# A change to a kernel

A Trainium2 kernel in raw Bass. Each change is traced through the code before it is run; then its result is given, and at the end why.

## The inputs

The reference program's inputs, by name, type and shape:

~~~text
x: float32 [16, 512, 128]
adj: float32 [512, 512]
L0_gnn_w1_loop: float32 [128, 128]
L0_gnn_w1_neigh: float32 [128, 128]
L0_gnn_b1: float32 [128]
L0_gnn_w2_loop: float32 [128, 128]
L0_gnn_w2_neigh: float32 [128, 128]
L0_gnn_b2: float32 [128]
L0_ffn_router_w1: float32 [128, 64]
L0_ffn_router_b1: float32 [64]
L0_ffn_router_w2: float32 [64, 6]
L0_ffn_router_b2: float32 [6]
L0_ffn_expert_w1: float32 [6, 128, 128]
L0_ffn_expert_b1: float32 [6, 128]
L0_ffn_expert_w2: float32 [6, 128, 128]
L0_ffn_expert_b2: float32 [6, 128]
L0_ffn_expert_w3: float32 [6, 128, 128]
L0_ffn_expert_b3: float32 [6, 128]
L1_gnn_node_vec1: float32 [512, 10]
L1_gnn_node_vec2: float32 [10, 512]
L1_gnn_W: float32 [896, 128]
L1_gnn_b: float32 [128]
L1_ffn_Wr: float32 [128, 8]
L1_ffn_br: float32 [8]
L1_ffn_ln_g: float32 [8, 128]
L1_ffn_ln_b: float32 [8, 128]
L1_ffn_W1: float32 [8, 128, 512]
L1_ffn_b1: float32 [8, 512]
L1_ffn_W2: float32 [8, 512, 128]
L1_ffn_b2: float32 [8, 128]
~~~

## The kernel

This version passes the check below. Parts that the changes do not touch are left out, as marked.

~~~python
from contextlib import ExitStack
import concourse.bass as bass
from concourse import mybir
P = 128
F32 = mybir.dt.float32
U32 = mybir.dt.uint32
I32 = mybir.dt.int32
ALU = mybir.AluOpType
ACT = mybir.ActivationFunctionType
AX = mybir.AxisListType
LN_EPS = 1e-5
PAD_LOGIT = -1e30
SPLIT = 8
GAP = 2
class Steps:
    def __init__(self, eng, sem):
        self.eng, self.sem, self.n = eng, sem, 0
    def add(self, ins):
        ins.then_inc(self.sem, 1)
        self.n += 1
    def wait(self):
        self.eng.wait_ge(self.sem, self.n)
    def clear(self):
        if self.n:
            self.wait()
        self.eng.sem_clear(self.sem)
        self.n = 0
def program(nc, x, adjT, w1_loop, w1_neigh, b1, w2_loop, w2_neigh, b2, rw1, rb1, rw2, rb2, ew1, eb1, ew2, eb2,
            ew3, eb3, nv1T, nv2, gW, gb, Wr, br, lngT, lnbT, W1, b1T, W2, b2e, out):
    B, N, D = x.shape
    T = B * N
    NT = N // P
    G = T // N
    GW = NT * D
    EB = ew1.shape[0]
    RH = rw1.shape[1]
    ED = W1.shape[0]
# ... lines 38 to 41 left out
    PARTS = ((0, SPLIT), (SPLIT, G))
    BLK = 256
    BT = BLK // P
    NBS = [((g1 - g0) * N * 2 + ED * (BLK - 1)) // BLK for g0, g1 in PARTS]
    NB_ALL = sum(NBS)
    MT = max(g1 - g0 for g0, g1 in PARTS) * NT
# ... lines 48 to 52 left out
    with ctx:
# ... lines 54 to 73 left out
        xs = sb("xs", [P, G * GW])
        big = sb("big", [P, G * GW])
# ... lines 76 to 94 left out
        gW_sb = sb("gW_sb", [P, 7, D])
        gb_bc = sb("gb_bc", [P, NT, D])
        Wr_sb = sb("Wr_sb", [P, ED])
        br_bc = sb("br_bc", [P, NT, ED])
# ... lines 99 to 104 left out
        ident = sb("ident", [P, P])
# ... lines 106 to 109 left out
        s1_bc = sb("s1_bc", [P, N])
        s2_bc = sb("s2_bc", [P, N])
        a1_bc = sb("a1_bc", [P, N])
        a2_bc = sb("a2_bc", [P, N])
# ... lines 114 to 118 left out
        ft = [sb(f"ft{k}", [P, NT, D]) for k in range(4)]
        fT = [sb(f"fT{k}", [P, 2 * N if k == 0 else N]) for k in range(3)]
# ... lines 121 to 124 left out
        work = sb("work", [P, 4 * N])
        uT, fTA = carve(work, (2, N), (2, N))
        xst, seen, tot, cum = carve(work, (2, NT, D), (ED * MT,), (ED * MT,), (ED * MT,))
        hT = sb("hT", [P, 2, HC, N])
# ... lines 129 to 134 stand in the diff
        ix = [sb(f"ix{k}", [P, NT, 8], U32) for k in range(2)]
        ixf = [sb(f"ixf{k}", [P, 2, NT]) for k in range(2)]
        oh = sb("oh", [P, 2, NT, 8])
        dl = sb("dl", [P, NT, 8])
# ... lines 139 to 141 left out
        ohD = sb("ohD", [P, 2, ED, G * NT])
        wD = sb("wD", [P, 2, G * NT])
        gapD = sb("gapD", [P, G * NT])
        slot = sb("slot", [P, 2, G * NT], U32)
        tri = sb("tri", [P, P])
        onesr = sb("onesr", [P, ED * MT])
        cnt = sb("cnt", [P, 6, ED])
        cnti = sb("cnti", [P, 2, ED], I32)
        iotab = sb("iotab", [1, NB_ALL])
        blkc = sb("blkc", [1, NB_ALL, ED - 1])
        blkf = sb("blkf", [1, NB_ALL])
        blk_e = sb("blk_e", [1, NB_ALL], I32)
# ... lines 154 to 156 left out
        W1s, W2s, xb, xT, yb = carve(big[:, 0:SPLIT * GW], (2, H + HC), (2, H + D), (2, BT, D), (2, BLK), (2, BT, D))
        yg = carve(big[:, SPLIT * GW:], (2, NT, D), (2, NT, D))
        cT = sb("cT", [8, N])
        bank = [ps(f"bank{k}", [P, 512]) for k in range(8)]
# ... lines 161 to 173 left out
        ln_f = [sem(f"ln_f{k}") for k in range(4)]
        turned = [sem(f"turned{k}") for k in range(4)]
        turned_sb = [sem(f"turned_sb{k}") for k in range(4)]
        aln_stats, aln_rstd, aln_f = sem("aln_stats"), sem("aln_rstd"), sem("aln_f")
        a_fp, a_fT, a_up, a_uT, a_hp, a_h, a_gp, a_g, a_z, a_zfree = [
            sem("a_" + s) for s in "fp fT up uT hp h gp g z zfree".split()]
        b_rp, b_rh, b_lp, b_lfree, b_hp, b_h, b_op, b_ofree, b_c, b_cp, b_cT, b_bias, b_biasfree, b_ask, b_exp = [
            sem("b_" + s) for s in "rp rh lp lfree hp h op ofree c cp cT bias biasfree ask exp".split()]
        c_fs, c_p, c_b = [sem("c_" + s) for s in "fs p b".split()]
        d_lp, d_exp = [sem("d_" + s) for s in "lp exp".split()]
        x_done = sem("x_done")
        slots_set = sem("slots_set")
        seen_ready, ranks_p, routed = sem("seen_ready"), sem("ranks_p"), sem("routed")
# ... lines 187 to 200 left out
        loads = [
# ... lines 202 to 207 left out
            (gW_sb[:, :, :], gW.rearrange("(k p) n -> p k n", p=P)),
            (gb_bc[:, :, :], gb),
            (Wr_sb[:, :], Wr), (br_bc[:, :, :], br),
# ... lines 211 to 214 left out
            (W2b[:, :, H:H + D], b2e),
        ]
        W_FIRST = 16 * len(first_loads)
        W_IN = 16 * len(loads)
        HID = [(1, 0), (1, 1), (2, 0), (1, 2), (2, 1), (1, 3), (2, 2), (1, 4), (2, 3), (1, 5), (2, 4), (2, 5)]
        NH = len(HID)
# ... lines 221 to 226 stand in the diff
        def grp(t, g, w=GW):
            return t[:, bass.ds(g * w, w)]
        def pipeline(eng, body, steps=None, at_route=None, after=None):
            def loop(a, b, part):
                if a < b:
                    if steps:
                        steps.clear()
                    with eng.Fori(a, b) as n:
                        body(n, True, True, 2, part)
                        if steps:
                            steps.clear()
            body(-1, False, False, 2, 0)
            if after:
                after(-1)
            body(0, True, False, 2, 0)
            if after:
# ... lines 243 to 256 stand in the diff
            sp.dma_start(nv2_sb, nv2).then_inc(nv_in, 16)
            def load_x(q):
                sp.dma_start(xs_v[:, QB * q:QB * q + QB], xr[:, QB * q:QB * q + QB]).then_inc(x_in[q], 16)
            load_x(0)
            for dst, src in first_loads:
                sp.dma_start(dst, src).then_inc(w_first, 16)
            for q in range(1, 4):
                load_x(q)
            for dst, src in loads:
                sp.dma_start(dst, src).then_inc(w_in, 16)
            x_rows = x.rearrange("b n d -> (b n) d").rearrange("(p r) d -> p (r d)", p=P)
            for part, nb in enumerate(NBS):
                rows = nb * BLK // P
                Xi = Xd[part].rearrange("(p r) d -> p (r d)", p=P)
                for r in range(0, rows, G * NT):
                    k = min(G * NT, rows - r)
                    sp.dma_start(Xi[:, r * D:(r + k) * D], x_rows[:, 0:k * D]).then_inc(slots_set, 16)
            def rows_of(slots, j, part):
                return slots[part][bass.ds((j - sum(NBS[:part])) * BLK, BLK), :].rearrange("(t p) d -> p t d", p=P)
# ... lines 276 to 286 left out
            cut = NBS[0]
# ... lines 288 to 311 left out
            with sp.Fori(0, G) as g:
                sp.wait_ge(x_done, g + 1)
                sp.dma_start(out[bass.ds(g, 1)].rearrange("b (c p) d -> p (b c) d", p=P),
                             grp(xs, g).rearrange("p (c d) -> p c d", c=NT)).then_inc(x_out, 16)
            sp.wait_ge(x_out, 16 * G)
        @block.gpsimd
        def _(pool):
# ... lines 319 to 323 left out
            for k in range(2):
                pool.memset(lg[k][:, :, :], PAD_LOGIT).then_inc(consts, 1)
            pool.memset(onesr[:, :], 1.0).then_inc(consts, 1)
# ... lines 327 to 337 left out
            step.clear()
            with pool.Fori(0, B // QB) as q:
# ... lines 340 to 343 left out
                step.clear()
            def rstd(k, n):
                pool.wait_ge(ln_stats[k], n)
                step.add(pool.tensor_tensor(ve[k][:, :], mv[k][:, :, 1], eps[:, 0:NT], ALU.add))
                step.wait()
                pool.tensor_tensor(rs[k][:, :], ve[k][:, :], neg_half[:, 0:NT], ALU.pow).then_inc(ln_rstd[k], 1)
            def stage(m, k, turn):
                if not (isinstance(turn, int) and turn == 0):
                    pool.wait_ge(scattered[k], turn * PER_SCATTER)
                pool.tensor_copy(xst[:, k, :, :].rearrange("p c d -> p (c d)"), grp(big, m)).then_inc(staged, 1)
                pool.wait_ge(staged, m + 1)
                step.add(pool.tensor_copy(ist[:, k, :, :], slot[:, :, bass.ds(m * NT, NT)]))
                step.wait()
            def send(k, part, tiles):
                for c in tiles:
                    for j in range(2):
# ... lines 360 to 373 stand in the diff
                if part == 1:
                    if isinstance(n, int) and n == SPLIT + 1:
                        pool.wait_ge(slots_set, 16 * FILLS)
                        pool.wait_ge(routed, 1)
                    m = n - (SPLIT + 1)
                    stage(m, 0, m)
                    send(0, 0, range(0, NT // 2))
                if nxt == 2:
                    rstd(0, n + 3)
                if prev:
                    rstd(2, n)
                    rstd(3, n)
                if cur:
                    rstd(1, n + 1)
                if part == 1:
                    send(0, 0, range(NT // 2, NT))
            def after(n):
                if n == 0:
                    pool.wait_ge(factors, 1)
                    pool.wait_ge(offset_p, 1)
# ... lines 394 to 399 stand in the diff
                send(k, 1, range(NT))
            step.clear()
            with pool.Fori(1, (G - SPLIT) // 2) as i:
                for k in range(2):
                    stage(i * 2 + (SPLIT + k), k, i + (SPLIT if k == 0 else 0))
                    send(k, 1, range(NT))
                step.clear()
            def gather(m, k, turn, part):
                if not (isinstance(turn, int) and turn == 0):
                    pool.wait_ge(g_used, m - 1)
                step.add(pool.tensor_copy(igt[:, k, :, :], slot[:, :, bass.ds(m * NT, NT)]))
                step.wait()
                for c in range(NT):
                    for j in range(2):
                        pool.indirect_dma_start(yg[k][:, j, c, :], None, Yd[part][:, :],
                                                bass.IndirectOffsetOnAxis(ap=igt[:, k, j, c:c + 1], axis=0)
                                                ).then_inc(gathered[k], 16)
            for part, (g0, g1) in enumerate(PARTS):
                done = sum(NBS[:part + 1])
# ... lines 419 to 430 left out
        def _(pe):
            mm = pe.matmul
            pe.wait_ge(consts, 10)
            pe.wait_ge(nv_in, 32)
            for c in range(NT):
                mm(bank[4 + c][:, :], nv1T_sb[:, c * P:(c + 1) * P], nv2_sb, start=True, stop=True).then_inc(scores_p, 1)
# ... lines 437 to 441 left out
            def first_layer(q, half, i):
                f = fA[:, half]
                done = q * QB
                def turn(b):
                    if b == 0:
                        pe.wait_ge(aln_f, q + 1)
                    if b > 0:
                        pe.wait_ge(a_fT, done + b)
                    for c in range(NT):
                        ins = pe.transpose(bank[0][:, c * P:(c + 1) * P], f[:, b, c * D:(c + 1) * D], ident[:, :])
                    ins.then_inc(a_fp, 1)
# ... lines 453 to 459 left out
                def hidden(b):
                    pe.wait_ge(a_fT, done + b + 1)
                    pe.wait_ge(a_uT, done + b + 1)
                    if b > 0:
                        pe.wait_ge(a_h, done + b)
                    mm(bank[2][:, :], wA[:, 0, :], fTA[:, b % 2, :], start=True, stop=False)
                    mm(bank[2][:, :], wA[:, 1, :], uT[:, b % 2, :], start=False, stop=True).then_inc(a_hp, 1)
# ... lines 467 to 479 left out
                turn(2)
                hidden(1)
                second(0)
                neigh(2)
                turn(3)
                hidden(2)
# ... lines 486 to 488 left out
                hidden(3)
                second(3)
                pe.wait_ge(a_g, done + QB)
                for c in range(NT):
                    pe.wait_ge(a_zfree, q * NT + (c + 1))
                    z = bank[4 + c % 2]
                    for m in range(NT):
                        mm(z[:, :], adjT_sb[:, m, c * P:(c + 1) * P], gA[:, m, :, :], start=(m == 0), stop=(m == NT - 1))
                    for b in range(QB):
                        ins = mm(z[:, b * D:(b + 1) * D], h1A[:, b, c * P:(c + 1) * P], wA[:, 2, :],
                                 start=False, stop=True, skip_group_check=True)
                    ins.then_inc(a_z, 1)
# ... lines 501 to 513 stand in the diff
                    pe.wait_ge(b_h, n * NH + (HID.index((1, e)) + 1))
                if not (isinstance(n, int) and n == 0 and j < 2):
                    pe.wait_ge(b_h, n * NH + (j - 1))
                w, f = (ew1_sb, fT0(n)) if layer == 1 else (ew2_sb, h1T[:, e % 2, :])
                mm(bank[3 + j % 2][:, :], w[:, e, :], f, start=True, stop=True).then_inc(b_hp, 1)
            def outp(n, e):
# ... lines 520 to 522 left out
                for c in range(NT):
                    ins = mm(bank[5 + e % 2][:, c * D:(c + 1) * D], h2T[:, e % 2, c * P:(c + 1) * P], ew3_sb[:, e, :],
                             start=True, stop=True)
                ins.then_inc(b_op, 1)
            def ranks(part):
                g0, g1 = PARTS[part]
                w = ED * NT * (g1 - g0)
                pe.wait_ge(seen_ready, part + 1)
                mm(bank[7][:, 0:w], tri[:, :], seen[:, 0:w], start=True, stop=True)
                mm(bank[7][:, w:2 * w], ones[:, :], seen[:, 0:w], start=True, stop=True,
                   skip_group_check=True).then_inc(ranks_p, 1)
            def body(n, cur, prev, nxt, part):
                if cur:
# ... lines 536 to 544 left out
                    for c in range(NT):
                        ins = pe.transpose(bank[1][0:8, c * P:(c + 1) * P], cB[:, c, :], ident[:, :])
                    ins.then_inc(b_cp, 1)
                    outp(n, 0)
                if prev:
                    turn(1, n)
                if cur:
                    hid(n, 6)
                    pe.wait_ge(b_cT, n + 1)
                    for c in range(NT):
                        ins = mm(bank[1][:, c * D:(c + 1) * D], cT[0:EB, c * P:(c + 1) * P], eb3_sb[:, :],
# ... lines 556 to 558 left out
                if nxt:
                    turn(0, n + 2, (turned_sb[1], n) if prev else None)
# ... lines 561 to 563 left out
                    outp(n, 2)
                if nxt:
                    pe.wait_ge(turned_sb[0], n + 2)
                    if cur:
# ... lines 568 to 582 stand in the diff
                        ins = mm(bank[2][:, c * EB:(c + 1) * EB], rhT[:, c * P:(c + 1) * P], rw2_sb[:, :],
                                 start=True, stop=True)
                    ins.then_inc(b_lp, 1)
                if cur:
                    hid(n, 9)
                    hid(n, 10)
                    outp(n, 3)
                    hid(n, 11)
                if prev:
                    turn(2, n, (turned_sb[0], n + 2) if nxt else (turned_sb[1], n))
# ... lines 593 to 603 stand in the diff
            for c in range(NT):
                ins = mm(bank[7][:, c * P:(c + 1) * P], ones[:, :], dia[:, c, :], start=True, stop=True)
            ins.then_inc(soft_sums_p, 1)
            pe.wait_ge(a_zfree, G + 2)
            pe.wait_ge(w_in, W_IN)
            for e in range(ED):
                for c in range(HC):
                    k = e * HC + c
                    ins = mm(bank[5][:, k:k + 1], W1b[:, e, c * P:(c + 1) * P], lnbT_sb[:, e:e + 1],
# ... lines 613 to 619 stand in the diff
                    pe.wait_ge(e_xT, j)
                for t in range(BT):
                    ins = pe.transpose(bank[0][:, t * P:(t + 1) * P], xb[:, par, t, :], ident[:, :])
                ins.then_inc(e_tp, 1)
            def hidden(j, par):
                pe.wait_ge(e_xT, j + 1)
                pe.wait_ge(e_w1, j + 1)
                if not (isinstance(j, int) and j < 2):
                    pe.wait_ge(e_h, j * HC - HC)
                for c in range(HC):
                    z = bank[1 + 2 * par + c // 2]
                    ins = mm(z[:, (c % 2) * BLK:(c % 2 + 1) * BLK], W1s[:, par, c * P:(c + 1) * P], xT[:, par, :],
                             start=True, stop=True)
                    if c % 2:
                        ins.then_inc(e_hp, 1)
            def outer(j, par):
                pe.wait_ge(e_h, j * HC + HC)
                pe.wait_ge(e_w2, j + 1)
                if not (isinstance(j, int) and j < 2):
                    pe.wait_ge(e_y, j - 1)
                for t in range(BT):
                    for k in range(HC):
                        ins = mm(bank[5 + par][:, t * D:(t + 1) * D], hT[:, par, k, t * P:(t + 1) * P],
                                 W2s[:, par, k * D:(k + 1) * D], start=(k == 0), stop=(k == HC - 1))
                ins.then_inc(e_yp, 1)
            turn_block(0, 0)
            hidden(0, 0)
            turn_block(1, 1)
# ... lines 648 to 654 stand in the diff
                    outer(i * 2 + (par - 1), 1 - par)
            j = NB_ALL - 2
            hidden(j, 0)
            turn_block(j + 1, 1)
            outer(j - 1, 1)
            hidden(j + 1, 1)
            outer(j, 0)
            outer(j + 1, 1)
        @block.scalar
        def _(act):
# ... lines 665 to 668 left out
            for c in range(NT):
                act.wait_ge(scores_max, c + 1)
                act.activation(adp[:, c, :], adp[:, c, :], ACT.Exp, bias=adm[:, 0, c:c + 1]).then_inc(scores_exp, 1)
            act.wait_ge(w_first, W_FIRST)
            def first_layer(q):
# ... lines 674 to 682 left out
                def relu(b):
                    act.wait_ge(a_hp, done + b + 1)
                    act.activation(h1A[:, b, :], bank[2][:, :], ACT.Relu, bias=b1_sb[:, :]).then_inc(a_h, 1)
# ... lines 686 to 706 left out
            def turned_copy(k, n, dst):
                act.wait_ge(turned[k], n)
                act.copy(dst, bank[0][:, :]).then_inc(turned_sb[k], 1)
            def hid(n, j):
# ... lines 711 to 716 left out
                dst, b = (h1T, eb1_sb) if layer == 1 else (h2T, eb2_sb)
                act.activation(dst[:, e % 2, :], bank[3 + j % 2][:, :], ACT.Relu, bias=b[:, e:e + 1]).then_inc(b_h, 1)
            def body(n, cur, prev, nxt, part):
                if cur:
                    hid(n, 0)
                    hid(n, 1)
                    hid(n, 2)
                    hid(n, 3)
                    hid(n, 4)
                    hid(n, 5)
                    act.wait_ge(b_cp, n + 1)
                    act.copy(cT[:, :], bank[1][0:8, :]).then_inc(b_cT, 1)
                if prev:
                    turned_copy(1, n, fT[1][:, :])
                if cur:
                    hid(n, 6)
                if nxt:
                    turned_copy(0, n + 2, fT0(n + 1))
                if cur:
                    hid(n, 7)
                    hid(n, 8)
                if nxt:
                    act.wait_ge(b_rp, n + 2)
                    act.activation(rhT[:, :], bank[1][0:RH, :], ACT.Relu, bias=rb1_sb[:, :]).then_inc(b_rh, 1)
                if cur:
                    hid(n, 9)
                if nxt:
                    act.wait_ge(b_ask, n * 2 + 3)
                    act.activation(ex[:, :, :], dl[:, :, :], ACT.Exp).then_inc(b_exp, 1)
                if cur:
                    hid(n, 10)
                    hid(n, 11)
                if nxt:
                    act.wait_ge(b_ask, n * 2 + 4)
                    act.activation(wt[:, 4, :], wt[:, 3, :], ACT.Exp).then_inc(b_exp, 1)
                if prev:
# ... lines 753 to 760 stand in the diff
                        act.wait_ge(e_hp, j * 2 + (c // 2 + 1))
                    if c == 0 and not (isinstance(j, int) and j < 2):
# ... lines 763 to 771 stand in the diff
        def _(dve):
            step = Steps(dve, dve_step)
            def dep(ins):
                step.add(ins)
                step.wait()
            dve.sem_inc(a_zfree, 2)
            dve.wait_ge(consts, 10)
            for c in range(NT):
                dve.wait_ge(scores_relu, c + 1)
                dve.tensor_reduce(adm[:, 0, c:c + 1], adp[:, c, :], AX.X, ALU.max, negate=True).then_inc(scores_max, 1)
            def softmax_sums():
                for c in range(NT):
                    dve.wait_ge(scores_exp, c + 1)
                    step.add(dve.tensor_reduce(adm[:, 1, c:c + 1], adp[:, c, :], AX.X, ALU.add))
                step.wait()
                dep(dve.reciprocal(adm[:, 2, :], adm[:, 1, :]))
                for c in range(NT):
                    step.add(dve.tensor_scalar(adp[:, c, :], adp[:, c, :], adm[:, 2, c:c + 1], None, ALU.mult))
                step.wait()
                for c in range(NT):
                    step.add(dve.tensor_reduce(adm[:, 3, c:c + 1], adp[:, c, :], AX.X, ALU.add))
# ... lines 793 to 796 left out
                dve.sem_inc(scores_dia, 1)
# ... lines 798 to 800 left out
            def after(n):
                if n == -1:
# ... lines 803 to 807 left out
                    dve.sem_inc(factors, 1)
# ... lines 809 to 827 left out
            def residual(q):
                half = (q % 2) * (QB * GW)
                for c in range(NT):
# ... lines 831 to 836 left out
                    dve.sem_inc(a_zfree, 1)
# ... lines 838 to 850 left out
            with dve.Fori(0, AQ - 1) as q:
# ... lines 852 to 854 left out
                step.clear()
# ... lines 856 to 858 left out
            dep(dve.tensor_tensor(b1_of, b1_of, bank[5][:, 0:ED * HC].rearrange("p (e c) -> p e c", e=ED), ALU.add))
            def stats(k, g, src=None):
                for c in range(NT):
                    step.add(dve.bn_stats(st[k][:, c, :], src[:, c, :] if src is not None
                                          else xs[:, bass.ds(g * GW + c * D, D)]))
                step.wait()
                for c in range(NT):
                    ins = dve.bn_aggr(mv[k][:, c, :], st[k][:, c, :])
                    if c < NT - 1:
                        step.add(ins)
                ins.then_inc(ln_stats[k], 1)
            def apply(k, n, g, src=None, dst=None):
                dve.wait_ge(ln_rstd[k], n)
                for c in range(NT):
                    ins = dve.tensor_scalar(ft[k][:, c, :] if dst is None else big[:, bass.ds(g * GW + c * D, D)],
                                            src[:, c, :] if src is not None else xs[:, bass.ds(g * GW + c * D, D)],
                                            mv[k][:, c, 0:1], rs[k][:, c:c + 1], ALU.subtract, ALU.mult)
# ... lines 876 to 883 stand in the diff
                step.wait()
                for c in range(NT):
                    step.add(dve.max_index(ix[k][:, c, :], mx[k][:, c, :], lg[k][:, c, :]))
                step.wait()
                dep(dve.tensor_copy(ixf[k][:, :, :], ix[k][:, :, 0:2].rearrange("p c j -> p j c")))
                for j in range(2):
                    step.add(dve.tensor_tensor(dst[j], iota8[:, :, :],
                                               ixf[k][:, j, :].unsqueeze(2).broadcast_to([P, NT, 8]), ALU.is_equal))
                step.wait()
            def mix(dst, a, b):
                for j, w in ((0, a), (1, b)):
                    step.add(dve.tensor_tensor(oh[:, j, :, :], oh[:, j, :, :],
                                               w.unsqueeze(2).broadcast_to([P, NT, 8]), ALU.mult))
                step.wait()
                return dve.tensor_tensor(dst, oh[:, 0, :, :], oh[:, 1, :, :], ALU.add)
            def route_b1(n):
                dve.wait_ge(b_lp, n + 1)
                top2(0, EB, rb2_bc, [oh[:, j, :, :] for j in range(2)])
                step.add(dve.tensor_tensor(dl[:, :, :], lg[0][:, :, :],
                                           mx[0][:, :, 0:1].broadcast_to([P, NT, 8]), ALU.subtract))
                step.wait()
                dve.sem_inc(b_ask, 1)
            def route_b2(n):
# ... lines 907 to 911 left out
                dep(dve.tensor_reduce(w[:, 2, :], dl[:, :, :], AX.X, ALU.add))
                dep(dve.tensor_tensor(w[:, 2, :], w[:, 2, :], w[:, 1, :], ALU.mult))
                step.add(dve.tensor_tensor(w[:, 3, :], w[:, 2, :], w[:, 1, :], ALU.subtract))
                step.wait()
                dve.sem_inc(b_ask, 1)
            def route_b3(n):
# ... lines 918 to 920 left out
                dep(dve.reciprocal(w[:, 6, :], w[:, 5, :]))
                dep(dve.tensor_tensor(w[:, 7, :], w[:, 4, :], w[:, 6, :], ALU.mult))
            def route_b4(n):
# ... lines 924 to 927 left out
                dve.sem_inc(b_c, 1)
            def combine(n, e):
                dve.wait_ge(b_op, n * EB + (e + 1))
                for c in range(NT):
                    xc = xs[:, bass.ds(n * GW + c * D, D)]
                    step.add(dve.scalar_tensor_tensor(out=xc, in0=bank[5 + e % 2][:, c * D:(c + 1) * D],
# ... lines 934 to 939 stand in the diff
                    combine(n, 0)
                if cur:
                    dve.wait_ge(b_bias, n + 1)
                    xg = grp(xs, n)
                    dep(dve.tensor_tensor(xg, xg, bank[1][:, :], ALU.add))
                    dve.sem_inc(b_biasfree, 1)
                if cur:
                    combine(n, 1)
                if cur:
                    combine(n, 2)
# ... lines 950 to 960 stand in the diff
                    apply(2, n, m)
                if nxt:
                    route_b2(n + 1)
                if cur:
                    combine(n, 3)
                if prev:
                    dve.wait_ge(ln_f[2], n)
                    stats(3, m, ft[2])
                if nxt:
                    route_b3(n + 1)
                if nxt == 2:
                    apply(0, n + 3, n + 2)
# ... lines 973 to 976 left out
                if cur:
                    stats(1, n)
                if nxt:
                    route_b4(n + 1)
                if cur:
                    apply(1, n + 1, n)
# ... lines 983 to 1032 stand in the diff
            def weights1(j, par, e):
                if not (isinstance(j, int) and j < 2):
                    dve.wait_ge(e_h, j * HC - HC)
                dve.tensor_copy(W1s[:, par, :], W1b[:, bass.ds(e, 1), :].rearrange("p a n -> p (a n)")).then_inc(e_w1, 1)
            def weights2(j, par, e):
# ... lines 1038 to 1040 left out
                dve.tensor_copy(W2s[:, par, :], W2b[:, bass.ds(e, 1), :].rearrange("p a n -> p (a n)")).then_inc(e_w2, 1)
# ... lines 1042 to 1044 left out
            def results(j, par):
# ... lines 1046 to 1048 left out
                dve.tensor_tensor(yb[:, par, :, :], bank[5 + par][:, 0:BT * D].rearrange("p (t d) -> p t d", t=BT),
                                  W2s[:, par, H:H + D].unsqueeze(1).broadcast_to([P, BT, D]), ALU.add).then_inc(e_y, 1)
            def block(j, par):
                inputs(j + 1, 1 - par)
                e = expert(j + 1)
                weights1(j + 1, 1 - par, e)
                results(j - 1, 1 - par)
                weights2(j + 1, 1 - par, e)
            def combine_last(m, k, turn):
                dve.wait_ge(gathered[k], turn * (16 * 2 * NT) + 16 * 2 * NT)
                dep(dve.tensor_copy(wc[:, :, :], wD[:, :, bass.ds(m * NT, NT)]))
                for j in range(2):
                    for c in range(NT):
                        xc = xs[:, bass.ds(m * GW + c * D, D)]
                        step.add(dve.scalar_tensor_tensor(out=xc, in0=yg[k][:, j, c, :], scalar=wc[:, j, c:c + 1],
                                                          in1=xc, op0=ALU.mult, op1=ALU.add))
# ... lines 1065 to 1070 stand in the diff
            for j in range(2):
                e = expert(j)
                weights1(j, j, e)
                weights2(j, j, e)
# ... lines 1075 to 1082 stand in the diff
            with dve.Fori(0, SPLIT // 2) as i:
                for k in range(2):
                    for q in range(GAP):
                        for par in range(2):
                            block(i * (4 * GAP) + (2 * (before + k * GAP + q) + par), par)
                    combine_last(i * 2 + k, k, i)
                step.clear()
            after = before + SPLIT * GAP
            with dve.Fori(after, pairs - 1) as i:
                for par in range(2):
                    block(i * 2 + par, par)
            block(NB_ALL - 2, 0)
            results(NB_ALL - 2, 0)
            results(NB_ALL - 1, 1)
            step.clear()
            with dve.Fori(SPLIT // 2, G // 2) as i:
                for k in range(2):
                    combine_last(i * 2 + k, k, i)
                step.clear()
# ... lines 1102 to 1139 left out
~~~

## The check

Each version is built for the chip and then run in the instruction-level simulator with its race detector on. The run must end, and the outputs must be finite and agree with the reference within bounds. A version can fail by a data race, a semaphore race, a deadlock, NaN or inf, wrong values, a read of memory that it has not written, or a refusal by the build. The simulator fills memory that was never written with NaN and refuses most reads of bytes that still belong to an earlier tile.

## Change 1, to the kernel above

~~~diff
--- before.py
+++ after.py
@@ -129,6 +129,8 @@
         h1A = hT[:, 0]
         gA = hT[:, 1].rearrange("p m (b d) -> p m b d", b=QB)
         rhT = sb("rhT", [RH, N])
+        fs_last = [fT[0][:, 0:N], fT[0][:, N:2 * N], ft[0][:, :, :].rearrange("p c d -> p (c d)"),
+                   ft[1][:, :, :].rearrange("p c d -> p (c d)")]
         h1T, h2T, fs = carve(hT[:, :, :, :].rearrange("p a b n -> p (a b n)"), (2, N), (2, N), (4, N))
         lg = [sb(f"lg{k}", [P, NT, 8]) for k in range(2)]
         mx = [sb(f"mx{k}", [P, NT, 8]) for k in range(2)]
@@ -221,6 +223,8 @@
         assert G == 2 * SPLIT and SPLIT % 2 == 0 and SPLIT == ED
         PER_SCATTER = 16 * 2 * NT
         SCATTERED = [[PER_SCATTER * SPLIT, 0], [PER_SCATTER * (SPLIT + SPLIT // 2), PER_SCATTER * (SPLIT // 2)]]
+        BESIDE = 10
+        assert NBS[0] > BESIDE
         block = ctx.enter_context(nc.Block())
         def fT0(m):
             return fT[0][:, bass.ds((m % 2) * N, N)]
@@ -243,14 +247,11 @@
                 after(0)
             loop(1, SPLIT + 1, 0)
             if at_route:
-                at_route(0)
+                at_route()
             body(SPLIT + 1, True, True, 2, 1)
             loop(SPLIT + 2, G - 2, 1)
             body(G - 2, True, True, 1, 1)
             body(G - 1, True, True, 0, 1)
-            body(G, False, True, 0, 1)
-            if at_route:
-                at_route(1)
         @block.sync
         def _(sp):
             sp.dma_start(nv1T_sb, nv1T).then_inc(nv_in, 16)
@@ -360,14 +361,16 @@
                         pool.indirect_dma_start(Xd[part][:, :],
                                                 bass.IndirectOffsetOnAxis(ap=ist[:, k, j, c:c + 1], axis=0),
                                                 xst[:, k, c, :], None).then_inc(scattered[k], 16)
+            def scaled(n, dst):
+                pool.wait_ge(turned_sb[1], n)
+                for k, by in enumerate((s1_bc, s2_bc, a1_bc, a2_bc)):
+                    pool.tensor_tensor(dst[k], fT[1][:, :], by[:, :], ALU.mult).then_inc(c_fs, 1)
+                pool.wait_ge(ln_f[1], n)
+                pool.tensor_tensor(grp(xs, n - 1), grp(xs, n - 1), gb_bc[:, :, :].rearrange("p a b -> p (a b)"),
+                                   ALU.add).then_inc(c_b, 1)
             def body(n, cur, prev, nxt, part):
                 if prev:
-                    pool.wait_ge(turned_sb[1], n)
-                    for k, by in enumerate((s1_bc, s2_bc, a1_bc, a2_bc)):
-                        pool.tensor_tensor(fs[:, k, :], fT[1][:, :], by[:, :], ALU.mult).then_inc(c_fs, 1)
-                    pool.wait_ge(ln_f[1], n)
-                    pool.tensor_tensor(grp(xs, n - 1), grp(xs, n - 1), gb_bc[:, :, :].rearrange("p a b -> p (a b)"),
-                                       ALU.add).then_inc(c_b, 1)
+                    scaled(n, [fs[:, k, :] for k in range(4)])
                 if prev and part == 0:
                     w = W1b[:, bass.ds(n - 1, 1), 0:H].rearrange("p a n -> p (a n)")
                     pool.tensor_tensor(w, w, lngT_sb[:, bass.ds(n - 1, 1)].broadcast_to([P, H]), ALU.mult).then_inc(gains, 1)
@@ -394,6 +397,11 @@
             pool.wait_ge(w_in, W_IN)
             rstd(0, 1)
             pipeline(pool, body, step, None, after)
+            stage(SPLIT - 1, 0, SPLIT - 1)
+            send(0, 0, range(NT))
+            scaled(G, fs_last)
+            rstd(2, G)
+            rstd(3, G)
             pool.wait_ge(routed, 2)
             for k in range(2):
                 stage(SPLIT + k, k, SPLIT if k == 0 else 0)
@@ -501,13 +509,26 @@
             with pe.Fori(0, B // QB // 2) as i:
                 for half in range(2):
                     first_layer(i * 2 + half, half, i)
-            def turn(k, n, bank_free=None):
+            def turn(k, n, bank_free=None, z=bank[0]):
                 if bank_free:
                     pe.wait_ge(*bank_free)
                 pe.wait_ge(ln_f[k], n)
                 for c in range(NT):
-                    ins = pe.transpose(bank[0][:, c * P:(c + 1) * P], ft[k][:, c, :], ident[:, :])
+                    ins = pe.transpose(z[:, c * P:(c + 1) * P], ft[k][:, c, :], ident[:, :])
                 ins.then_inc(turned[k], 1)
+            def graph(n, f):
+                pe.wait_ge(c_fs, n * 4)
+                for c in range(NT):
+                    for k in range(5):
+                        ins = mm(bank[7][:, c * D:(c + 1) * D], (fT[1] if k == 0 else f[k - 1])[:, c * P:(c + 1) * P],
+                                 gW_sb[:, k if k < 3 else k + 2, :], start=(k == 0), stop=(k == 4))
+                ins.then_inc(c_p, 1)
+            def logits(n, z):
+                pe.wait_ge(turned_sb[2], n)
+                for c in range(NT):
+                    ins = mm(z[:, c * ED:(c + 1) * ED], fT[2][:, c * P:(c + 1) * P], Wr_sb[:, :],
+                             start=True, stop=True)
+                ins.then_inc(d_lp, 1)
             def hid(n, j):
                 layer, e = HID[j]
                 if layer == 2:
@@ -568,15 +589,9 @@
                         pe.wait_ge(b_biasfree, n + 1)
                     mm(bank[1][0:RH, :], rw1_sb[:, :], fT0(n + 1), start=True, stop=True).then_inc(b_rp, 1)
                 if prev:
-                    pe.wait_ge(c_fs, n * 4)
                     if part == 1:
                         pe.wait_ge(routed, 1)
-                    for c in range(NT):
-                        for k in range(5):
-                            f = fT[1][:, c * P:(c + 1) * P] if k == 0 else fs[:, k - 1, c * P:(c + 1) * P]
-                            w = gW_sb[:, k if k < 3 else k + 2, :]
-                            ins = mm(bank[7][:, c * D:(c + 1) * D], f, w, start=(k == 0), stop=(k == 4))
-                    ins.then_inc(c_p, 1)
+                    graph(n, [fs[:, k, :] for k in range(4)])
                 if nxt:
                     pe.wait_ge(b_rh, n + 2)
                     for c in range(NT):
@@ -593,11 +608,7 @@
                 if cur:
                     outp(n, 4)
                 if prev:
-                    pe.wait_ge(turned_sb[2], n)
-                    for c in range(NT):
-                        ins = mm(bank[2][:, c * ED:(c + 1) * ED], fT[2][:, c * P:(c + 1) * P], Wr_sb[:, :],
-                                 start=True, stop=True)
-                    ins.then_inc(d_lp, 1)
+                    logits(n, bank[2])
                 if cur:
                     outp(n, 5)
             pe.wait_ge(scores_dia, 1)
@@ -613,7 +624,7 @@
                              start=True, stop=True)
             ins.then_inc(offset_p, 1)
             pipeline(pe, body)
-            ranks(1)
+            turn(1, G, None, bank[7])
             def turn_block(j, par):
                 pe.wait_ge(xb_in[par], (j // 2) * 16 + 16)
                 if not (isinstance(j, int) and j < 1):
@@ -648,7 +659,15 @@
             hidden(1, 1)
             turn_block(2, 0)
             outer(0, 0)
-            with pe.Fori(1, NB_ALL // 2 - 1) as i:
+            beside = {3: lambda: graph(G, fs_last), 5: lambda: turn(2, G, None, bank[7]),
+                      6: lambda: logits(G, bank[7]), 7: lambda: ranks(1)}
+            for j in range(2, BESIDE):
+                hidden(j, j % 2)
+                turn_block(j + 1, 1 - j % 2)
+                outer(j - 1, 1 - j % 2)
+                if j in beside:
+                    beside[j]()
+            with pe.Fori(BESIDE // 2, NB_ALL // 2 - 1) as i:
                 for par in range(2):
                     hidden(i * 2 + par, par)
                     turn_block(i * 2 + (par + 1), 1 - par)
@@ -753,8 +772,6 @@
                     turned_copy(2, n, fT[2][:, :])
             act.wait_ge(w_in, W_IN)
             pipeline(act, body)
-            act.wait_ge(seen_ready, 2)
-            act.activation(wD[:, 1, :], gapD[:, :], ACT.Exp).then_inc(d_exp, 1)
             def gelus(j, par):
                 for c in range(HC):
                     if c % 2 == 0:
@@ -763,9 +780,11 @@
                         act.wait_ge(e_yp, j - 1)
                     act.activation(hT[:, par, c, 0:BLK], bank[1 + 2 * par + c // 2][:, (c % 2) * BLK:(c % 2 + 1) * BLK],
                                    ACT.Gelu, bias=W1s[:, par, H + c:H + c + 1]).then_inc(e_h, 1)
-            gelus(0, 0)
-            gelus(1, 1)
-            with act.Fori(1, NB_ALL // 2) as i:
+            for j in range(BESIDE):
+                gelus(j, j % 2)
+            act.wait_ge(seen_ready, 2)
+            act.activation(wD[:, 1, :], gapD[:, :], ACT.Exp).then_inc(d_exp, 1)
+            with act.Fori(BESIDE // 2, NB_ALL // 2) as i:
                 for par in range(2):
                     gelus(i * 2 + par, par)
         @block.vector
@@ -876,8 +895,8 @@
                     if c < NT - 1:
                         step.add(ins)
                 ins.then_inc(ln_f[k], 1)
-            def top2(k, E, bias, dst):
-                dep(dve.tensor_tensor(lg[k][:, :, 0:E], bank[2][:, 0:NT * E].rearrange("p (c e) -> p c e", c=NT),
+            def top2(k, E, bias, dst, z=bank[2]):
+                dep(dve.tensor_tensor(lg[k][:, :, 0:E], z[:, 0:NT * E].rearrange("p (c e) -> p c e", c=NT),
                                       bias[:, :, :], ALU.add))
                 for c in range(NT):
                     step.add(dve.max(mx[k][:, c, :], lg[k][:, c, :]))
@@ -934,6 +953,16 @@
                                                       scalar=cB[:, c, e:e + 1], in1=xc, op0=ALU.mult, op1=ALU.add))
                 step.wait()
                 dve.sem_inc(b_ofree, 1)
+            def graph(n, m):
+                dve.wait_ge(c_p, n)
+                dve.wait_ge(c_b, n)
+                xg = grp(xs, m)
+                dep(dve.tensor_tensor(xg, xg, bank[7][:, :], ALU.add))
+                stats(2, m)
+            def choose(n, m, z):
+                dve.wait_ge(d_lp, n)
+                top2(1, ED, br_bc, [ohD[:, j, :, bass.ds(m * NT, NT)].rearrange("p e c -> p c e") for j in range(2)], z)
+                dep(dve.tensor_tensor(gapD[:, bass.ds(m * NT, NT)], mx[1][:, :, 1], mx[1][:, :, 0], ALU.subtract))
             def body(n, cur, prev, nxt, part):
                 m = n - 1
                 if cur:
@@ -950,11 +979,7 @@
                 if nxt == 2:
                     stats(0, n + 2)
                 if prev:
-                    dve.wait_ge(c_p, n)
-                    dve.wait_ge(c_b, n)
-                    xg = grp(xs, m)
-                    dep(dve.tensor_tensor(xg, xg, bank[7][:, :], ALU.add))
-                    stats(2, m)
+                    graph(n, m)
                 if nxt:
                     route_b1(n + 1)
                 if prev:
@@ -983,50 +1008,51 @@
                 if prev:
                     apply(3, n, m, ft[2], big)
                 if prev:
-                    dve.wait_ge(d_lp, n)
-                    top2(1, ED, br_bc, [ohD[:, j, :, bass.ds(m * NT, NT)].rearrange("p e c -> p c e") for j in range(2)])
-                    dep(dve.tensor_tensor(gapD[:, bass.ds(m * NT, NT)], mx[1][:, :, 1], mx[1][:, :, 0], ALU.subtract))
-            def at_route(part):
+                    choose(n, m, bank[2])
+            def cut(part):
                 g0, g1 = PARTS[part]
                 MTp = NT * (g1 - g0)
-                w = ED * MTp
-                b0 = sum(NBS[:part])
-                nb = NBS[part]
-                def et(t):
-                    return t[:, 0:w].rearrange("p (e t) -> p e t", e=ED)
-                ohs = [ohD[:, j, :, g0 * NT:g1 * NT] for j in range(2)]
-                dep(dve.tensor_tensor(et(seen), ohs[0], ohs[1], ALU.add))
+                return g0, g1, MTp, ED * MTp, [ohD[:, j, :, g0 * NT:g1 * NT] for j in range(2)]
+            def et(t, w):
+                return t[:, 0:w].rearrange("p (e t) -> p e t", e=ED)
+            def seen_of(part):
+                g0, g1, MTp, w, ohs = cut(part)
+                dep(dve.tensor_tensor(et(seen, w), ohs[0], ohs[1], ALU.add))
                 dve.sem_inc(seen_ready, 1)
+            def counts_of(part):
+                g0, g1, MTp, w, ohs = cut(part)
                 dve.wait_ge(ranks_p, part + 1)
                 dep(dve.tensor_copy(tot[:, 0:w], bank[7][:, w:2 * w]))
-                dep(dve.tensor_tensor_scan(cum[:, 0:w], onesr[:, 0:w], tot[:, 0:w], 0.0, ALU.mult, ALU.add))
+                step.add(dve.tensor_tensor_scan(cum[:, 0:w], onesr[:, 0:w], tot[:, 0:w], 0.0, ALU.mult, ALU.add))
+                dep(dve.tensor_reduce(cnt[:, 0, :], et(tot, w), AX.X, ALU.add))
                 step.add(dve.tensor_tensor(cum[:, 0:w], cum[:, 0:w], tot[:, 0:w], ALU.subtract))
-                dep(dve.tensor_reduce(cnt[:, 0, :], et(tot), AX.X, ALU.add))
                 dep(dve.tensor_scalar(cnti[:, 0, :], cnt[:, 0, :], float(BLK - 1), None, ALU.add))
                 dep(dve.tensor_scalar(cnti[:, 1, :], cnti[:, 0, :], BLK.bit_length() - 1, None, ALU.arith_shift_right))
                 dep(dve.tensor_copy(cnt[:, 1, :], cnti[:, 1, :]))
                 dep(dve.tensor_tensor_scan(cnt[:, 2, :], onesr[:, 0:ED], cnt[:, 1, :], 0.0, ALU.mult, ALU.add))
                 dep(dve.tensor_tensor(cnt[:, 3, :], cnt[:, 2, :], cnt[:, 1, :], ALU.subtract))
                 dep(dve.tensor_scalar(cnt[:, 4, :], cnt[:, 3, :], float(BLK), None, ALU.mult))
-                dep(dve.tensor_tensor(cnt[:, 5, :], cnt[:, 4, :], et(cum)[:, :, 0], ALU.subtract))
-                dep(dve.tensor_tensor(et(cum), et(cum), cnt[:, 5, :].unsqueeze(2).broadcast_to([P, ED, MTp]), ALU.add))
+                dep(dve.tensor_tensor(cnt[:, 5, :], cnt[:, 4, :], et(cum, w)[:, :, 0], ALU.subtract))
                 dep(dve.tensor_tensor(cum[:, 0:w], cum[:, 0:w], bank[7][:, 0:w], ALU.add))
+            def slots_of(part):
+                g0, g1, MTp, w, ohs = cut(part)
+                dep(dve.tensor_tensor(et(cum, w), et(cum, w), cnt[:, 5, :].unsqueeze(2).broadcast_to([P, ED, MTp]), ALU.add))
                 for j in range(2):
-                    dep(dve.tensor_tensor(et(tot), ohs[j], et(cum), ALU.mult))
-                    dep(dve.tensor_reduce(seen[:, j * MTp:(j + 1) * MTp], et(tot).rearrange("p e t -> p t e"), AX.X, ALU.add))
+                    dep(dve.tensor_tensor(et(tot, w), ohs[j], et(cum, w), ALU.mult))
+                    dep(dve.tensor_reduce(seen[:, j * MTp:(j + 1) * MTp], et(tot, w).rearrange("p e t -> p t e"), AX.X, ALU.add))
                 dep(dve.tensor_copy(slot[:, :, g0 * NT:g1 * NT], seen[:, 0:2 * MTp].rearrange("p (j t) -> p j t", j=2)))
+                dve.sem_inc(routed, 1)
+            def blocks_of(part):
+                b0, nb = sum(NBS[:part]), NBS[part]
                 dep(dve.tensor_tensor(blkc[:, 0:nb, :], cnt[0:1, 2, 0:ED - 1].unsqueeze(1).broadcast_to([1, nb, ED - 1]),
                                       iotab[:, 0:nb].unsqueeze(2).broadcast_to([1, nb, ED - 1]), ALU.is_le))
                 dep(dve.tensor_reduce(blkf[:, b0:b0 + nb], blkc[:, 0:nb, :], AX.X, ALU.add))
                 dep(dve.tensor_copy(blk_e[:, b0:b0 + nb], blkf[:, b0:b0 + nb]))
-                dve.sem_inc(routed, 1)
-                if part == 1:
-                    dve.wait_ge(d_exp, 1)
-                    dep(dve.tensor_scalar(gapD[:, :], wD[:, 1, :], 1.0, None, ALU.add))
-                    dep(dve.reciprocal(wD[:, 0, :], gapD[:, :]))
-                    dep(dve.tensor_tensor(wD[:, 1, :], wD[:, 1, :], wD[:, 0, :], ALU.mult))
-            stats(0, 0)
-            apply(0, 1, 0)
+            def at_route():
+                seen_of(0)
+                counts_of(0)
+                slots_of(0)
+                blocks_of(0)
             pipeline(dve, body, step, at_route, after)
             def expert(j):
                 return dve.value_load(blk_e[0:1, bass.ds(j, 1)], min_val=0, max_val=ED - 1)
@@ -1065,6 +1091,8 @@
                     step.wait()
                 dve.sem_inc(g_used, 1)
                 dve.sem_inc(x_done, 1)
+            dve.wait_ge(turned[1], G)
+            dve.tensor_copy(fT[1][:, :], bank[7][:, :]).then_inc(turned_sb[1], 1)
             dve.wait_ge(gains, ED)
             dve.wait_ge(staged, SPLIT)
             inputs(0, 0)
@@ -1075,8 +1103,30 @@
             inputs(1, 1)
             pairs = NB_ALL // 2
             before = (NBS[0] + 1) // 2 + 1
-            block(1, 1)
-            with dve.Fori(1, before) as i:
+            last = G - 1
+            def scores_last():
+                dve.wait_ge(turned[2], G)
+                dve.tensor_copy(fT[2][:, :], bank[7][:, :]).then_inc(turned_sb[2], 1)
+                apply(3, G, last, ft[2], big)
+            def normalised_last():
+                apply(2, G, last)
+                dve.wait_ge(ln_f[2], G)
+                stats(3, last, ft[2])
+            def chosen_last():
+                choose(G, last, bank[7])
+                seen_of(1)
+            beside = {3: lambda: graph(G, last), 4: normalised_last, 5: scores_last, 6: chosen_last,
+                      7: lambda: counts_of(1), 8: lambda: slots_of(1), 9: lambda: blocks_of(1)}
+            for j in range(1, BESIDE):
+                block(j, j % 2)
+                if j in beside:
+                    beside[j]()
+            step.clear()
+            dve.wait_ge(d_exp, 1)
+            dep(dve.tensor_scalar(gapD[:, :], wD[:, 1, :], 1.0, None, ALU.add))
+            dep(dve.reciprocal(wD[:, 0, :], gapD[:, :]))
+            dep(dve.tensor_tensor(wD[:, 1, :], wD[:, 1, :], wD[:, 0, :], ALU.mult))
+            with dve.Fori(BESIDE // 2, before) as i:
                 for par in range(2):
                     block(i * 2 + par, par)
             step.clear()
~~~

### Trace

1. Hunks, in the diff's order.
- Adds `fs_last`, four `[P, N]` views over `fT[0]` (both halves), `ft[0]` and `ft[1]`.
- Adds `BESIDE = 10` and an assert on `NBS[0]`.
- `pipeline`: `at_route()` loses its argument; `body(G, False, True, 0, 1)` and `at_route(1)` go, for every engine that uses it.
- Pool: `scaled(n, dst)` is split out. After the pipeline come `stage(SPLIT - 1, 0, SPLIT - 1)`, `send`, `scaled(G, fs_last)`, `rstd(2, G)`, `rstd(3, G)`.
- PE: `turn` gets `z`; `graph` and `logits` become functions. `turn(1, G, None, bank[7])` replaces `ranks(1)`. Blocks 2 to 9 are unrolled, with last-group work on bank 7.
- ACT: blocks 0 to 9 are unrolled, and the `d_exp` activation comes after them.
- DVE: `top2` gets `z`; `graph` and `choose` are new. `at_route` is split into `seen_of`, `counts_of`, `slots_of`, `blocks_of`. The calls `stats(0, 0)` and `apply(0, 1, 0)` before `pipeline` are deleted. Blocks 1 to 9 are unrolled with the last group's DVE work, then the gate arithmetic on `gapD` and `wD`.

2. `fs_last` over live data? `scaled(G, fs_last)` begins with `pool.wait_ge(turned_sb[1], n)` at n = G = 16. DVE raises that count only after `dve.wait_ge(turned[1], G)`, which PE raises at `turn(1, G, None, bank[7])`. PE's matmuls start and complete in program order, as the Trainium skill's TensorE page says. So the `ft[0]` transposes of `turn(0, 16)` and the `fT0(15)` reads in `hid(15, ...)` are finished. The read of `ft[1]` is `turn(1, G)` itself. The overwrites are ordered.

3. Why not the old `fs`? It lies in `hT`, which `gelus` writes for the blocks. `graph(G, fs_last)` reads `fT[0]`, `ft[0]`, `ft[1]` and `fT[1]`, none of them in `hT`. Its wait is `c_fs >= 64`: four increments for each n from 1 to 16, the last four from `scaled(G, fs_last)`. The count fits.

4. Bank 7 against the blocks: `turn_block` uses bank 0, `hidden` banks 1 to 4, `outer` banks 5 and 6. On bank 7, `turn(1, G)` waits `ln_f[1] >= 16`, which `apply(1, 16, 15)` raises after DVE's `graph(15, 14)` has read bank 7. Next, `graph(G)` needs `c_fs >= 64`, hence `turned_sb[1] >= 16`, hence the bank 7 copy finished. `turn(2, G)` needs `ln_f[2] >= 16`, raised by `apply(2, G, last)` after the bank 7 add. `logits` waits `turned_sb[2] >= 16`, after the copy. `ranks(1)` waits `seen_ready >= 2`, after `choose`. The bank changes hands in order.

5. DVE and PE in the unrolled part: DVE index 3 holds `graph(G, last)`, waiting `c_p >= 16`; PE issues its graph at j = 3 after `outer(2, 0)`. That `outer` needs `e_w2 >= 3`, from `weights2(2, ...)` in DVE's `block(1, 1)`. PE's `hidden(3)` and `turn_block(4)` need inputs and weights made by DVE's `block(2)` and `block(3)`, all before DVE's index 3 entry. PE's `ranks(1)` is at j = 7 and DVE's `counts_of(1)` after block 7; the `seen_of(1)` it needs is at DVE index 6. No cycle appears among the printed waits here.

6. Counts on the scattering side: pool's removed `body(16)` staged m = 16 - 9 = 7; the new `stage(SPLIT - 1, 0, SPLIT - 1)` stages 7, so `staged` reaches 8 as DVE's `dve.wait_ge(staged, SPLIT)` needs. `routed` still gets one increment in `at_route` and one in `slots_of(1)`. In `counts_of`, `cum` is scanned through `step.add`, the next `dep` waits for both, and the subtraction follows; the read of `cnt[:, 5, :]` comes behind `dep` waits. This closes.

7. The deleted calls: who now raises `ln_stats[0]` and `ln_f[0]` for group 0? In the old code `stats(0, 0)` gave `ln_stats[0] = 1`, pool's `rstd(0, 1)` before its pipeline gave `ln_rstd[0] = 1`, and `apply(0, 1, 0)` filled `ft[0]` and gave `ln_f[0] = 1`. The diff adds neither call back: `at_route` is followed directly by `pipeline(dve, body, step, at_route, after)`. `stats` and `apply` are defined after the first-layer code, and every printed line between those definitions and `pipeline` only defines functions.

8. First trip, `body(-1, False, False, 2, 0)`, on DVE. `if nxt == 2: stats(0, n + 2)` runs `stats(0, 1)` and makes `ln_stats[0] = 1`. Pool's `rstd(0, 1)` passes on it, with group 1's statistics, and makes `ln_rstd[0] = 1`. DVE then reaches `route_b1(0)`, whose first line is `dve.wait_ge(b_lp, n + 1)`, that is `b_lp >= 1`. DVE's `apply(0, n + 3, n + 2)` lies further down the same body, behind `route_b1`, `route_b2` and `route_b3`.

9. Can `b_lp` reach 1 without that `apply`? PE's `body(-1)` calls `turn(0, 1, None)`, which does `pe.wait_ge(ln_f[k], n)`: `ln_f[0] >= 1`. The only printed increment of `ln_f[0]` is `ins.then_inc(ln_f[k], 1)` in `apply`. The `b_lp` increment comes later on PE, after `turned_sb[0] >= 1` and `b_rh >= 1`. ACT's `turned_copy(0, 1, fT0(0))` waits `turned[0] >= 1`, from the blocked `turn`. So PE waits on DVE's `apply`, and DVE waits on PE's `b_lp`. The cycle is closed on every schedule.

10. Could an unseen line supply the missing increment? The count says no: pool has one `rstd(0, 1)` before the pipeline and `rstd(0, n + 3)` from 2 upward, and `apply(0, n + 3, n + 2)` starts at wait value 2, group 1. With the deleted call, `ln_f[0]` was exactly 1 for group 0 and 2 for group 1. A second unseen source would have broken those matching numbers and the group index in the passing version.

11. Pool does not break the cycle: its `body(-1)` runs `rstd(0, 2)`, waiting `ln_stats[0] >= 2`, which only a later DVE `stats(0, ...)` would give. It stalls too.

12. Weighing: the deferred tail holds together in banks, buffers and counts as far as printed. The lost prologue for group 0 stops DVE, PE, ACT and pool in the first pipeline body, before any routing, output or tail code runs. Wrong statistics for group 0 would be a value fault, but no output is reached. Nothing printed shows the build refusing an operand first. The forecast is a hang.

Verdict before the run: it deadlocks (chance of passing: 3 in 100).

### Result

The version deadlocked.

~~~text
DeadlockException: Deadlock detected!
simulate(): machine quiescent with 65 timeline(s) still parked — deadlock:
  core 0 I-1368: parked on SemWait { wait: SyncWait { sync_type: semaphore, id: 130, ant_name: Some("ln_f0"), wait_mode: sem_ge_imm, wait_value: Some(1), wait_reg: None }, receive_overhead_ns: 29 }
  core 0 I-2687: parked on SemWait { wait: SyncWait { sync_type: semaphore, id: 134, ant_name: Some("turned0"), wait_mode: sem_ge_imm, wait_value: Some(1), wait_reg: None }, receive_overhead_ns: 8 }
[cut]
~~~

## Trying a fix

Steps 7 to 9 found this fault. I-1368 is parked on ln_f0 at value 1, which fits PE's turn(0, 1); I-2687 on turned0 at value 1 fits ACT's turned_copy(0, 1, ...). The rest is cut. Group 0's stats and apply must run before DVE's pipeline.

~~~diff
--- before.py
+++ after.py
@@ -1054,4 +1054,6 @@
                 slots_of(0)
                 blocks_of(0)
+            stats(0, 0)
+            apply(0, 1, 0)
             pipeline(dve, body, step, at_route, after)
             def expert(j):
~~~

The two calls give ln_stats[0] its first count before group 1's statistics and ln_f[0] its first count before DVE waits on b_lp, so all first-body waits regain their sources. They stand where the passing version had them, and the step counts follow. The remaining risk is the deferred tail, which no run has reached: its bank 7 handovers, counts and placement between blocks agree in the printed code, but waits on left-out lines could still disagree. Chance of passing: 90 in 100.

The patched version passed the check.

The run confirms that the two restored calls supply what was missing and that the deferred tail ends with correct values under the check; the patched version was not run on a chip. It does not prove any single hunk of the tail, since none was tested alone. The patch cures the fault and gives up no part of the deferral. The two calls could also stand directly after the definition of `apply`.

## Why change 1 failed

The deciding rule comes from the code: a wait needs an increment that does not stand behind that same wait, either directly or through the waits of other engines. Before the change, `stats(0, 0)` and `apply(0, 1, 0)` stood ahead of `pipeline` on DVE and obeyed it, because they gave group 0 its counts without standing behind any wait in DVE's first pipeline body. The hang guide of the Trainium skill names unsatisfiable semaphore waits as a cause of hangs, so a chip would hang too.

The trace in hindsight. The cause given is the real one. Steps 7 to 9 decided it, and they hold.

Step 5 is false in one place: "PE's `hidden(3)` and `turn_block(4)` need inputs and weights made by DVE's `block(2)` and `block(3)`". Their printed waits on DVE's work are `e_xT >= 4` and `e_w1 >= 4`. The calls `inputs(3, 1)` and `weights1(3, 1, e)` in `block(2, 0)` serve them, the first of these likely, since the body of `inputs` is left out. `block(3, 1)` is not needed.

Step 10 argued about left-out lines from matching counts; the result agrees with it. The tail order in steps 2 to 6 was not reached in the failing run; the patched version keeps it unchanged and passed.

To carry over. When a block of helper code is replaced and calls next to it are deleted, list each semaphore those calls raised, and check that the first trip of the pipeline still gets its first increment from code that does not stand behind a wait for it, either directly or through the waits of other engines.
